# A change to a kernel

A Trainium2 kernel in Tile. Each change is traced through the code before it is run; then its result is given, and at the end why.

## The inputs

From the reference program:

~~~python
kernel_name = 'mk_metaformer_d2_conv_nhwc96_c05b38'
~~~

The reference program's inputs, by name, type and shape:

~~~text
x: float32 [8, 128, 128, 96]
L0_conv_w1: float32 [192, 96]
L0_conv_soa1_scale: float32 [1]
L0_conv_soa1_bias: float32 [1]
L0_conv_cw0: float32 [16, 9, 192, 2]
L0_conv_cw1: float32 [8, 4, 192, 2]
L0_conv_cw2: float32 [24, 13, 192, 2]
L0_conv_sp_w: float32 [48, 96]
L0_conv_bn_gamma: float32 [48]
L0_conv_bn_beta: float32 [48]
L0_conv_bn_mean: float32 [48]
L0_conv_bn_var: float32 [48]
L0_conv_fc1: float32 [36, 144]
L0_conv_mlp_scale: float32 [1]
L0_conv_mlp_bias: float32 [1]
L0_conv_fc2: float32 [576, 36]
L0_conv_w2: float32 [96, 192]
L0_ffn_W1: float32 [384, 96]
L0_ffn_b1: float32 [384]
L0_ffn_W2: float32 [96, 384]
L0_ffn_b2: float32 [96]
L1_conv_w1: float32 [192, 96]
L1_conv_soa1_scale: float32 [1]
L1_conv_soa1_bias: float32 [1]
L1_conv_cw0: float32 [16, 9, 192, 2]
L1_conv_cw1: float32 [8, 4, 192, 2]
L1_conv_cw2: float32 [24, 13, 192, 2]
L1_conv_sp_w: float32 [48, 96]
L1_conv_bn_gamma: float32 [48]
L1_conv_bn_beta: float32 [48]
L1_conv_bn_mean: float32 [48]
L1_conv_bn_var: float32 [48]
L1_conv_fc1: float32 [36, 144]
L1_conv_mlp_scale: float32 [1]
L1_conv_mlp_bias: float32 [1]
L1_conv_fc2: float32 [576, 36]
L1_conv_w2: float32 [96, 192]
L1_ffn_W1: float32 [384, 96]
L1_ffn_b1: float32 [384]
L1_ffn_W2: float32 [96, 384]
L1_ffn_b2: float32 [96]
~~~

## The kernel

This version passes the check below.

~~~python
from contextlib import ExitStack
import numpy as np
import concourse.bass as bass
import concourse.tile as tile
from concourse import mybir
from concourse._compat import with_exitstack
from concourse.masks import make_identity
F32 = mybir.dt.float32
F16 = mybir.dt.float16
F8 = mybir.dt.float8e5
AF = mybir.ActivationFunctionType
ALU = mybir.AluOpType
AX = mybir.AxisListType
PSUM = bass.MemoryType.PSUM
DRAM = bass.MemoryType.DRAM
B, H, W, C = 8, 128, 128, 96
M = 2 * C
NS = 3
SC = 48
RHID = 36
HID = 4 * C
NKW = W // 2 + 1
HH = H // 2
SCALES = ((16, 9), (8, 4), (24, 13))
NHS = sum(h for h, _ in SCALES)
NWS = sum(w for _, w in SCALES)
NG = 2 * NHS
GP = 112
RG = 8
RH = RG // 2
NRG = H // RG
KC = 4
NKC = NKW // KC
UM = 48
NA, NY = 3, 8
LAG = 2
WE = M + SC
SPECTRAL = (
    ("P", 0, 3), ("F", 0, 2), ("F", 6, -1), ("P", 3, 1), ("F", 2, 0), ("P", 4, 0), ("F", 1, 1),
    ("F", 3, 0), ("P", 5, 0), ("P", 1, 2), ("F", 4, 0), ("P", 6, 0), ("F", 5, 0), ("P", 2, 2),
    ("P", 7, 0),
)
SPATIAL = (
    ("S", 0, 3), ("S", 1, 2), ("S", 4, 0), ("S", 3, 1), ("S", 5, 0), ("S", 2, 2), ("S", 6, 0),
    ("S", 7, -1),
)
LAYER_INS = (
    "conv_w1", "conv_soa1_scale", "conv_soa1_bias", "cw", "conv_sp_w", "conv_bn_gamma",
    "conv_bn_beta", "conv_bn_mean", "conv_bn_var", "conv_fc1", "conv_mlp_scale",
    "conv_mlp_bias", "conv_fc2", "conv_w2", "ffn_W1", "ffn_b1", "ffn_W2", "ffn_b2",
)
def _cubic(t, a=-0.75):
    t = abs(t)
    if t <= 1.0:
        return (a + 2) * t**3 - (a + 3) * t**2 + 1.0
    if t < 2.0:
        return a * t**3 - 5 * a * t**2 + 8 * a * t - 4 * a
    return 0.0
def _resize_mat(old, new):
    m = np.zeros((new, old), np.float32)
    for j in range(new):
        s = j * (old - 1) / (new - 1)
        f = int(np.floor(s))
        for k in range(-1, 3):
            m[j, min(max(f + k, 0), old - 1)] += _cubic(s - (f + k))
    return m
def _constants():
    n = np.arange(128)
    ang = 2 * np.pi * ((n[:, None] * n[None, :]) % 128) / 128
    cos, sin = np.cos(ang), np.sin(ang)
    f = np.concatenate([cos[:, :65], -sin[:, 1:64]], 1) / 128
    fwd, inv = [], []
    for p in range(2):
        c, s = cos[:HH, p::2], sin[:HH, p::2]
        fwd.append(np.block([[c, -s], [s, c]]))
        inv.append(np.block([[c.T, s.T], [-s.T, c.T]]))
    d = np.concatenate([cos[:65], -sin[1:64]], 0) * 2 / 128
    d[0] /= 2
    d[64] /= 2
    rh = np.concatenate([_resize_mat(h, H) for h, _ in SCALES], 1).T
    rh = np.concatenate([rh[:, 0::2], rh[:, 1::2]], 1)
    rh2 = np.zeros((GP, 128))
    rh2[:NHS] = rh
    rh2[64:] = rh
    rw = np.concatenate([_resize_mat(w, NKW) for _, w in SCALES], 1).T
    mask = np.zeros((GP, NS))
    at = 0
    for s, (h, _) in enumerate(SCALES):
        for ri in range(2):
            mask[64 * ri + at : 64 * ri + at + h, s] = 1
        at += h
    made = dict(dft=f, fwd=np.stack(fwd, 1), inv=np.stack(inv, 1), idft=d, rh=rh2, rw=rw, mask=mask)
    return {k: np.ascontiguousarray(v, dtype=np.float32) for k, v in made.items()}
def _bc(ap, n):
    p, a = ap.shape
    return ap.unsqueeze(2).to_broadcast([p, a, n])
def _bc_mid(ap, n):
    p, a = ap.shape
    return ap.unsqueeze(1).to_broadcast([p, n, a])
@with_exitstack
def metaformer_kernel(ctx: ExitStack, tc: tile.TileContext, x, cst, layers, out):
    nc = tc.nc
    mm = nc.tensor.matmul
    dram = ctx.enter_context(tc.tile_pool(name="dram", bufs=1, space=DRAM))
    const = ctx.enter_context(tc.tile_pool(name="const", bufs=1))
    pp = ctx.enter_context(tc.tile_pool(name="psum", bufs=4, space=PSUM))
    def bank2(name):
        return pp.tile([128, 2, 512], F32, name=name, tag="d")
    ident = const.tile([128, 128], F32, name="ident")
    make_identity(nc, ident)
    kt = {}
    for k, v in cst.items():
        kt[k] = const.tile(list(v.shape), F32, name=f"k_{k}")
        nc.sync.dma_start(kt[k], v)
    ones = const.tile([128, 128], F32, name="ones")
    nc.vector.memset(ones, 1.0)
    mid = [dram.tile([W, H, C], F32, name=f"mid{b}") for b in range(B)]
    u_d = [dram.tile([NKW, GP, M], F32, name=f"u_d{l}") for l in range(len(layers))]
    a_d = [dram.tile([128, HH, 2, M], F32, name=f"a_d{i}") for i in range(NA)]
    y_d = [dram.tile([128, HH, 2, C], F32, name=f"y_d{i}") for i in range(NY)]
    def small_filters(us, l, p):
        pad = us.tile([NKW, GP - 2 * NHS, M], F32, name="pad", bufs=1)
        nc.gpsimd.memset(pad, 0.0)
        nc.sync.dma_start(u_d[l][:, NHS:64, :], pad)
        cws = []
        for m0 in range(0, M, UM):
            cw = us.tile([NWS, UM, NG], F32, name=f"cw{m0}", bufs=1)
            nc.sync.dma_start(cw, p["cw"][:, m0 : m0 + UM, :])
            cws.append(cw)
        for ri in range(2):
            u = us.tile([NKW, NHS, M], F32, name="u")
            for m0 in range(0, M, 16):
                ps = bank2("ps_u")[:NKW]
                for j in range(2):
                    m1 = (m0 + 8 * j) % UM
                    mm(
                        ps[:, j, : 8 * NHS].rearrange("p (m n) -> p m n", n=NHS),
                        kt["rw"],
                        cws[m0 // UM][:, m1 : m1 + 8, ri * NHS : (ri + 1) * NHS],
                        start=True,
                        stop=True,
                    )
                for j in range(2):
                    dst = u[:, :, m0 + 8 * j : m0 + 8 * j + 8].rearrange("p n m -> p m n")
                    o = ps[:, j, : 8 * NHS].rearrange("p (m n) -> p m n", n=NHS)
                    if j:
                        nc.vector.tensor_copy(dst, o)
                    else:
                        nc.scalar.copy(dst, o)
            nc.sync.dma_start(u_d[l][:, 64 * ri : 64 * ri + NHS, :], u)
    def prepare(us, l, p):
        wt = {}
        def load(name, shape, view, pool=us):
            t = pool.tile(shape, F32, name=f"{name}_{l}" if pool is const else name)
            nc.sync.dma_start(t, view)
            return t
        def kept(name, shape, dtype=F32):
            wt[name] = const.tile(shape, dtype, name=f"{name}_{l}")
            return wt[name]
        def row(v, n):
            return v.partition_broadcast(n)
        K1 = C + 1
        gam = load("gam", [K1, SC], row(p["conv_bn_gamma"], K1))
        bet = load("bet", [K1, SC], row(p["conv_bn_beta"], K1))
        bmu = load("bmu", [K1, SC], row(p["conv_bn_mean"], K1))
        bva = load("bva", [K1, SC], row(p["conv_bn_var"], K1))
        bns = us.tile([K1, SC], F32, name="bns")
        t0 = us.tile([K1, SC], F32, name="bn_t0")
        nc.vector.tensor_scalar(bva, bva, 1e-5, None, ALU.add)
        nc.scalar.activation(t0, bva, AF.Sqrt)
        nc.vector.reciprocal(bns, t0)
        nc.vector.tensor_tensor(t0, bns, bns, ALU.mult)
        nc.vector.tensor_tensor(t0, t0, bva, ALU.mult)
        nc.vector.tensor_scalar(t0, t0, -0.5, 1.5, ALU.mult, ALU.add)
        nc.vector.tensor_tensor(bns, bns, t0, ALU.mult)
        nc.vector.tensor_tensor(bns, bns, gam, ALU.mult)
        nc.vector.tensor_tensor(t0, bmu, bns, ALU.mult)
        raw = us.tile([C, WE], F32, name="raw")
        nc.sync.dma_start(raw[:, :M], p["conv_w1"])
        spw = load("spw", [C, SC], p["conv_sp_w"])
        nc.vector.tensor_tensor(raw[:, M:], spw, bns[:C], ALU.mult)
        fc1g = load("fc1g", [C, RHID], p["conv_fc1"][:C, :])
        fc1s = load("fc1s", [SC, RHID], p["conv_fc1"][C:, :])
        cen = us.tile([C, C], F32, name="cen")
        nc.vector.tensor_scalar(cen, ident[:C, :C], -1.0 / C, None, ALU.add)
        ps = bank2("ps_w")
        mm(ps[:C, 0, :WE], cen, raw, start=True, stop=True)
        mm(ps[:C, 1, :RHID], cen, fc1g, start=True, stop=True)
        w1 = kept("w1", [K1, WE])
        nc.scalar.copy(w1[:C], ps[:C, 0, :WE])
        nc.vector.memset(w1[C:], 0.0)
        nc.vector.tensor_tensor(w1[C:, M:], bet[C:], t0[C:], ALU.subtract)
        nc.scalar.mul(kept("fc1g", [C, RHID]), ps[:C, 1, :RHID], 1.0 / (H * W))
        nc.scalar.mul(kept("fc1s", [SC, RHID]), fc1s, 1.0 / (H * W))
        nc.sync.dma_start(kept("fc2", [RHID, NS * M]), p["conv_fc2"])
        nc.sync.dma_start(kept("mlp_s", [RHID, 1]), row(p["conv_mlp_scale"], RHID))
        nc.sync.dma_start(kept("mlp_b", [RHID, 1]), row(p["conv_mlp_bias"], RHID))
        soa_s = load("soa_s", [128, 1], row(p["conv_soa1_scale"], 128))
        nc.vector.tensor_scalar(kept("dft", [128, 128]), kt["dft"], soa_s, None, ALU.mult)
        dc = kept("dc", [HH, 1])
        nc.sync.dma_start(dc, row(p["conv_soa1_bias"], HH))
        nc.vector.tensor_scalar(dc, dc, 2.0, None, ALU.mult)
        nc.sync.dma_start(kept("w2a", [128, C]), p["conv_w2"][:128, :])
        w2b = kept("w2b", [128, 2 * C])
        nc.vector.memset(w2b, 0.0)
        for i in range(2):
            nc.sync.dma_start(w2b[64 * i : 64 * i + 64, i * C : (i + 1) * C], p["conv_w2"][128:, :])
        def quantised(name, shape, view):
            t = us.tile(shape, F32, name=f"{name}_f")
            nc.sync.dma_start(t, view)
            q = kept(f"{name}_q", shape, F8)
            nc.vector.tensor_copy(q, t, saturate=False)
            return q
        quantised("f1", [C, HID], p["ffn_W1"])
        quantised("f2", [128, HID // 128, C], p["ffn_W2"].rearrange("(k p) c -> p k c", p=128))
        b1q = quantised("b1", [128, HID // 128], p["ffn_b1"].rearrange("(k p) -> p k", p=128))
        b2q = quantised("b2", [128, C], p["ffn_b2"].partition_broadcast(128))
        nc.vector.tensor_copy(kept("b1", [128, HID // 128]), b1q)
        nc.vector.tensor_copy(kept("b2", [128, C], F16), b2q)
        return wt
    with tc.tile_pool(name="us", bufs=2) as us:
        wts = [prepare(us, l, p) for l, p in enumerate(layers)]
        for l, p in enumerate(layers):
            small_filters(us, l, p)
    xTs = [const.tile([C + 1, RG, 128], F32, name=f"xT{i}") for i in range(2)]
    for t in xTs:
        nc.vector.memset(t[C:], 1.0)
    ab = ctx.enter_context(tc.tile_pool(name="ab", bufs=2))
    def rows(ap, g):
        return ap.rearrange("w (s h) c -> w s h c", s=2)[:, :, g * RH : (g + 1) * RH, :]
    def row_stats(xt, eps, tag, want_mean):
        st = ab.tile([128, RG, 6], F32, name=f"st_{tag}")
        for j in range(RG):
            nc.vector.bn_stats(st[:, j, :], xt[:, j, :])
        me, qe, mo, qo = (st[:, :, i] for i in (1, 2, 4, 5))
        dm = ab.tile([128, RG], F32, name=f"dm_{tag}")
        nc.vector.tensor_tensor(dm, me, mo, ALU.subtract)
        mean = None
        if want_mean:
            mean = ab.tile([128, RG], F32, name=f"mean_{tag}")
            nc.vector.scalar_tensor_tensor(mean, dm, 0.5, mo, ALU.mult, ALU.add)
        nc.vector.scalar_tensor_tensor(dm, dm, 0.25, dm, ALU.mult, ALU.mult)
        var = ab.tile([128, RG], F32, name=f"var_{tag}")
        nc.vector.scalar_tensor_tensor(var, qe, C * eps, qo, ALU.add, ALU.add)
        nc.vector.scalar_tensor_tensor(var, var, 1.0 / C, dm, ALU.mult, ALU.add)
        std = ab.tile([128, RG], F32, name=f"std_{tag}")
        nc.scalar.activation(std, var, AF.Sqrt)
        return var, std, mean
    def inverse_std(var, std, tag):
        rs = ab.tile([128, RG], F32, name=f"rs_{tag}")
        nc.vector.reciprocal(rs, std)
        nc.vector.scalar_tensor_tensor(std, rs, -0.5, var, ALU.mult, ALU.mult)
        nc.vector.tensor_tensor(std, std, rs, ALU.mult)
        nc.vector.scalar_tensor_tensor(rs, std, 1.5, rs, ALU.add, ALU.mult)
        return rs
    class Job:
        def __init__(self, l, b):
            self.l, self.b, self.wt = l, b, wts[l]
            self.n = l * B + b
            self.src = x[b] if l == 0 else mid[b]
            self.dst = out[b] if l == len(layers) - 1 else mid[b]
            self.a, self.y = a_d[self.n % NA], y_d[self.n % NY]
    def pixels(jb, g):
        wt = jb.wt
        xt = ab.tile([128, 2, RH, C], F32, name="xt", bufs=3)
        nc.sync.dma_start(xt, rows(jb.src, g))
        yield
        if g == 0:
            jb.gs = ab.tile([C, NRG], F32, name="gs")
            jb.acc = ab.tile([128, 4, SC], F32, name="acc")
        xt = xt.rearrange("p s h c -> p (s h) c")
        var, std, _ = row_stats(xt, 1e-6, "a", False)
        yield
        rs = inverse_std(var, std, "a")
        xn = ab.tile([128, RG, C], F32, name="xn_a")
        nc.gpsimd.tensor_tensor(xn, xt, _bc(rs, C), ALU.mult)
        yield
        pt = bank2("pt_a").rearrange("p a (r t) -> p (a r) t", t=128)[:C]
        for j in range(RG):
            nc.tensor.transpose(pt[:, j, :], xn[:, j, :], ident)
        xT = xTs[g % 2]
        nc.scalar.activation(xT[:C], pt, AF.Copy, accum_out=jb.gs[:, g : g + 1])
        yield
        eos = []
        for i in range(0, RH, 2):
            pw = bank2("pw")[:, :, : 2 * WE]
            for s in range(2):
                for j in range(2):
                    o = pw[:, s, j * WE : (j + 1) * WE]
                    mm(o, xT[:, s * RH + i + j, :], wt["w1"], start=True, stop=True)
            r = ab.tile([128, 2, 2, WE], F32, name="r")
            nc.scalar.activation(r.rearrange("p s j c -> p s (j c)"), pw, AF.Relu)
            xs = ab.tile([128, 2, 2, M], F32, name="xs")
            pv = pw.rearrange("p s (j c) -> p s j c", c=WE)
            nc.vector.tensor_tensor(xs, pv[:, :, :, :M], r[:, :, :, :M], ALU.mult)
            rc = r[:, :, :, M:].rearrange("p s j c -> p (s j) c")
            eo = ab.tile([128, 2, 2, M], F32, name="eo")
            nc.gpsimd.tensor_tensor(eo[:, 0], xs[:, 0], xs[:, 1], ALU.add)
            nc.gpsimd.tensor_tensor(eo[:, 1], xs[:, 0], xs[:, 1], ALU.subtract)
            if g == 0 and i == 0:
                nc.gpsimd.tensor_copy(jb.acc, rc)
            else:
                nc.gpsimd.tensor_tensor(jb.acc, jb.acc, rc, ALU.add)
            eos.append(eo)
            yield
        at = ab.tile([128, RH, 2, M], F32, name="at")
        for i in range(0, RH, 2):
            pa = bank2("pa")[:, :, : 2 * M].rearrange("p e (j m) -> p e j m", m=M)
            for e in range(2):
                mm(pa[:, e], wt["dft"], eos[i // 2][:, e], start=True, stop=True)
            nc.scalar.copy(at[:, i : i + 2].rearrange("p j e m -> p e j m"), pa)
            if i + 2 < RH:
                yield
        nc.sync.dma_start(jb.a[:, g * RH : (g + 1) * RH], at)
        if g == NRG - 1:
            gate(jb)
        yield
    def gate(jb):
        wt = jb.wt
        gsum = ab.tile([C, 1], F32, name="gsum")
        nc.vector.tensor_reduce(gsum, jb.gs, AX.X, ALU.add)
        sacc = ab.tile([128, SC], F32, name="sacc")
        nc.vector.tensor_reduce(sacc, jb.acc.rearrange("p r s -> p s r"), AX.X, ALU.add)
        ps = bank2("ps_g")
        mm(ps[:SC, 0, 0:1], sacc, ones[:, 0:1], start=True, stop=True)
        ssum = ab.tile([SC, 1], F32, name="ssum")
        nc.vector.tensor_copy(ssum, ps[:SC, 0, 0:1])
        ph = ps[:RHID, 1, 0:1]
        mm(ph, wt["fc1g"], gsum, start=True, stop=False)
        mm(ph, wt["fc1s"], ssum, start=False, stop=True)
        hr = ab.tile([RHID, 1], F32, name="hr")
        hm = ab.tile([RHID, 1], F32, name="hm")
        nc.vector.tensor_scalar(hr, ph, 0.0, None, ALU.max)
        nc.vector.scalar_tensor_tensor(hm, hr, wt["mlp_s"], hr, ALU.mult, ALU.mult)
        nc.vector.tensor_tensor(hm, hm, wt["mlp_b"], ALU.add)
        hb = ab.tile([RHID, GP], F32, name="hb")
        nc.vector.tensor_scalar(hb, ones[:RHID, :GP], hm, None, ALU.mult)
        pl = bank2("pl")[:GP]
        mm(pl[:, 0, : 2 * M], hb, wt["fc2"][:, : 2 * M], start=True, stop=True)
        mm(pl[:, 1, :M], hb, wt["fc2"][:, 2 * M :], start=True, stop=True)
        lg = ab.tile([GP, NS, M], F32, name="lg", bufs=1)
        nc.scalar.copy(lg[:, :2, :], pl[:, 0, : 2 * M].rearrange("p (a b) -> p a b", b=M))
        nc.scalar.copy(lg[:, 2, :], pl[:, 1, :M])
        mx = ab.tile([GP, M], F32, name="mx", bufs=1)
        nc.vector.tensor_tensor(mx, lg[:, 0, :], lg[:, 1, :], ALU.max)
        nc.vector.tensor_tensor(mx, mx, lg[:, 2, :], ALU.max)
        nc.vector.tensor_tensor(lg, lg, _bc_mid(mx, NS), ALU.subtract)
        nc.scalar.activation(lg, lg, AF.Exp)
        den = mx
        nc.vector.tensor_tensor(den, lg[:, 0, :], lg[:, 1, :], ALU.add)
        nc.vector.tensor_tensor(den, den, lg[:, 2, :], ALU.add)
        nc.vector.reciprocal(den, den)
        rw = ab.tile([GP, M], F32, name="rw")
        nc.vector.tensor_scalar(rw, lg[:, 0, :], kt["mask"][:, 0:1], None, ALU.mult)
        for s in (1, 2):
            nc.vector.scalar_tensor_tensor(
                rw, lg[:, s, :], kt["mask"][:, s : s + 1], rw, ALU.mult, ALU.add
            )
        nc.vector.tensor_tensor(rw, rw, den, ALU.mult)
        jb.rw = rw
    def kws(k):
        return KC if k < NKC - 1 else KC + 1
    def frequencies(jb, k):
        wt = jb.wt
        n, k0 = kws(k), k * KC
        al = ab.tile([128, KC + 1, 2 * M], F32, name="al")
        ut = ab.tile([GP, KC + 1, M], F32, name="ut")
        av = jb.a.rearrange("k h e m -> h k (e m)")
        nc.sync.dma_start(al[:64, :n], av[:, k0 : k0 + n])
        lo, hi = (1 if k == 0 else 0), min(n, KC)
        if k == 0:
            nc.gpsimd.memset(al[64:, 0, :], 0.0)
        if n > KC:
            nc.gpsimd.memset(al[64:, KC, :], 0.0)
        nc.sync.dma_start(al[64:, lo:hi], av[:, 64 + k0 + lo : 64 + k0 + hi])
        nc.sync.dma_start(ut[:, :n], u_d[jb.l][k0 : k0 + n].rearrange("k n m -> n k m"))
        yield
        nc.gpsimd.tensor_tensor(ut[:, :n], ut[:, :n], _bc_mid(jb.rw, n), ALU.mult)
        if k == 0:
            nc.vector.tensor_scalar(al[:HH, 0, :M], al[:HH, 0, :M], wt["dc"], None, ALU.add)
        yield
        xfs = []
        for j in range(0, n, 2):
            u = min(2, n - j)
            sl = [(i, 0, j + i, 0, 128) for i in range(u)]
            sl += [(u, 64 * i, j + i, 128, 64) for i in range(u)]
            py = bank2("py").rearrange("p a (b e k) -> p (a b) e k", e=2, k=128)
            pf = bank2("pf")
            for e in range(2):
                for t, p0, jj, m0, nm in sl:
                    mm(
                        py[p0 : p0 + nm, t, e, :],
                        al[:, jj, e * M + m0 : e * M + m0 + nm],
                        kt["fwd"][:, e, :],
                        start=True,
                        stop=True,
                    )
            for t, p0, jj, m0, nm in sl:
                for i in range(2):
                    mm(
                        pf[p0 : p0 + nm, i, t * 128 : (t + 1) * 128],
                        ut[64 * i : 64 * i + NHS, jj, m0 : m0 + nm],
                        kt["rh"][64 * i : 64 * i + NHS, :],
                        start=True,
                        stop=True,
                    )
            cf = ab.tile([128, 2, 3, 128], F32, name="cf")
            pr = ab.tile([128, 2, 6, 2, HH], F32, name="pr")
            xf = ab.tile([128, 3, 2, 128], F32, name="xf", bufs=3)
            yv = py.rearrange("p t e (r k) -> p (t e) r k", k=HH)
            xv = xf.rearrange("p t e f -> p (t e) f")
            for t0, t1, q in ((0, 3, 128),) if u == 2 else ((0, 1, 128), (1, 2, 64)):
                cv = cf[:q, :, t0:t1, :].rearrange("p r t f -> p r (t f)")
                nc.scalar.copy(cv, pf[:q, :, t0 * 128 : t1 * 128])
                cr, ci = (cv[:, i, :].rearrange("p (t k) -> p t k", k=HH) for i in range(2))
                te = slice(2 * t0, 2 * t1)
                p0, p1, yq = pr[:q, 0, te], pr[:q, 1, te], yv[:q, te]
                crb = cr.unsqueeze(2).to_broadcast([q, 2 * (t1 - t0), 2, HH])
                nc.vector.tensor_tensor(p0, yq, crb, ALU.mult)
                nc.vector.scalar_tensor_tensor(
                    p1[:, :, 0, :], yq[:, :, 1, :], -1.0, ci, ALU.mult, ALU.mult
                )
                nc.vector.tensor_tensor(p1[:, :, 1, :], yq[:, :, 0, :], ci, ALU.mult)
                nc.gpsimd.tensor_tensor(
                    xv[:q, te],
                    p0.rearrange("p t r k -> p t (r k)"),
                    p1.rearrange("p t r k -> p t (r k)"),
                    ALU.add,
                )
            xfs.append((j, u, xf))
            if j + u != n - 1:
                yield
        zt = ab.tile([128, 2, (KC + 1) * C], F32, name="zt")
        for j, u, xf in xfs:
            pz = bank2("pz")
            for e in range(2):
                o = pz[:, e, :]
                kb = 64 * u
                mm(o[:, : u * C], xf[:kb, u, e, :], wt["w2b"][:kb, : u * C], start=True, stop=False)
                for t in range(u):
                    mm(
                        o[:, t * C : (t + 1) * C],
                        xf[:, t, e, :],
                        wt["w2a"],
                        start=False,
                        stop=t == u - 1,
                    )
            nc.scalar.copy(zt[:, :, j * C : (j + u) * C], pz[:, :, : u * C])
            if j + u != n - 1:
                yield
        pi = bank2("pi")
        for e in range(2):
            mm(pi[:, e, : n * C], kt["inv"][:, e, :], zt[:, e, : n * C], start=True, stop=True)
        yo = ab.tile([128, (KC + 1) * C], F32, name="yo")
        nc.scalar.copy(yo[:, : n * C], pi[:, 0, : n * C])
        yt = ab.tile([128, KC + 1, 2, C], F32, name="yt")
        for s, op in enumerate((ALU.add, ALU.subtract)):
            nc.vector.tensor_tensor(
                yt[:, :n, s, :],
                yo[:, : n * C].rearrange("p (k c) -> p k c", c=C),
                pi[:, 1, : n * C].rearrange("p (k c) -> p k c", c=C),
                op,
            )
        yv = jb.y.rearrange("k h s c -> h k (s c)")
        lo, hi = (1 if k == 0 else 0), min(n, KC)
        yi = yt.rearrange("p k s c -> p k (s c)")
        nc.sync.dma_start(yv[:, k0 : k0 + n], yi[:64, :n])
        nc.sync.dma_start(yv[:, 64 + k0 + lo : 64 + k0 + hi], yi[64:, lo:hi])
        yield
    def tokens(jb, g):
        wt = jb.wt
        v = ab.tile([128, RH, 2, C], F32, name="v", bufs=3)
        nc.sync.dma_start(v, jb.y[:, g * RH : (g + 1) * RH])
        xr = ab.tile([128, 2, RH, C], F32, name="xr", bufs=4)
        nc.sync.dma_start(xr, rows(jb.src, g))
        yield
        pr = bank2("ps_r")
        for s in range(2):
            mm(
                pr[:, s, : RH * C].rearrange("p (h c) -> p h c", c=C),
                kt["idft"],
                v[:, :, s, :],
                start=True,
                stop=True,
            )
        xv = xr.rearrange("p s h c -> p s (h c)")
        nc.vector.tensor_tensor(xv, pr[:, :, : RH * C], xv, ALU.add)
        x8 = xr.rearrange("p s h c -> p (s h) c")
        var, std, mean = row_stats(x8, 1e-5, "c", True)
        yield
        rs = inverse_std(var, std, "c")
        xn = ab.tile([128, RG, C], F32, name="xn_c")
        for j in range(RG):
            nc.vector.tensor_scalar(
                xn[:, j, :], x8[:, j, :], mean[:, j : j + 1], rs[:, j : j + 1],
                ALU.subtract, ALU.mult,
            )
        yield
        pt = bank2("pt_c")[:C]
        for j in range(RG):
            nc.tensor.transpose(pt[:, j // 4, (j % 4) * 128 : (j % 4 + 1) * 128], xn[:, j, :], ident)
        xq = ab.tile([C, 2, 512], F8, name="xq")
        nc.scalar.activation(xq, pt, AF.Copy, saturate=False)
        yield
        h8 = ab.tile([128, 3, 1024], F8, name="h8")
        for k in range(3):
            pm = bank2("pm")
            fk = wt["f1_q"][:, k * 128 : (k + 1) * 128]
            for s in range(2):
                mm(pm[:, s, :], fk, xq[:, s, :], start=True, stop=True)
            y16 = ab.tile([128, 2, 512], F16, name="y16", bufs=3)
            nc.scalar.copy(y16, pm)
            a16 = ab.tile([128, 2, 512], F16, name="a16", bufs=3)
            nc.vector.tensor_scalar(a16, y16, wt["b1"][:, k : k + 1], 0.0, ALU.add, ALU.max)
            nc.gpsimd.tensor_copy(
                h8[:, k, :].rearrange("p (a b) -> p a b", a=2), a16, saturate=False
            )
            yield
        po = bank2("po")
        for j in range(RG):
            for k in range(3):
                mm(
                    po[:, j // 4, (j % 4) * C : (j % 4 + 1) * C],
                    h8[:, k, j * 128 : (j + 1) * 128],
                    wt["f2_q"][:, k, :],
                    start=k == 0,
                    stop=k == 2,
                )
        o16 = ab.tile([128, RG, C], F16, name="o16")
        nc.scalar.copy(o16.rearrange("p (a b) c -> p a (b c)", a=2), po[:, :, : RH * C])
        nc.vector.tensor_tensor(o16, o16, _bc_mid(wt["b2"], RG), ALU.add)
        y = ab.tile([128, 2, RH, C], F32, name="y")
        nc.gpsimd.tensor_tensor(y.rearrange("p s h c -> p (s h) c"), x8, o16, ALU.add)
        nc.sync.dma_start(rows(jb.dst, g), y)
        yield
    stages = {"P": pixels, "F": frequencies, "S": tokens}
    def run(jobs, offset, table):
        at = {}
        n = NRG * len(jobs)
        for t in range(-3, n + max(offset.values()) + 3):
            for stage, step, ahead in table:
                i = t - offset[stage] + ahead
                if not 0 <= i < n:
                    continue
                if step == 0:
                    at[stage, i] = stages[stage](jobs[i // NRG], i % NRG)
                next(at[stage, i])
    for l in range(len(layers)):
        jobs = [Job(l, b) for b in range(B)]
        run(jobs, {"P": 0, "F": NRG + LAG}, SPECTRAL)
        run(jobs, {"S": 0}, SPATIAL)
def kernel(**inputs):
    import concourse.bacc as _bacc
    from concourse.bass_utils import run_bass_kernel_spmd as _run
    nc = _bacc.Bacc("TRN2", target_bir_lowering=False, num_devices=1)
    arrays = {}
    def give(name, a):
        a = np.ascontiguousarray(a)
        arrays[f"in_{name}_dram"] = a
        dt = mybir.dt.from_np(a.dtype)
        return nc.dram_tensor(f"in_{name}_dram", a.shape, dt, kind="ExternalInput").ap()
    x = give("x", np.asarray(inputs["x"]).transpose(0, 2, 1, 3))
    cst = {k: give(f"c_{k}", v) for k, v in _constants().items()}
    layers = []
    for l in range(2):
        p = {}
        for name in LAYER_INS:
            if name == "cw":
                cw = np.zeros((NWS, M, 2, NHS), np.float32)
                hs = ws = 0
                for s, (h, w) in enumerate(SCALES):
                    v = np.asarray(inputs[f"L{l}_conv_cw{s}"])
                    cw[ws : ws + w, :, :, hs : hs + h] = v.transpose(1, 2, 3, 0)
                    hs, ws = hs + h, ws + w
                a = cw.reshape(NWS, M, NG)
            else:
                a = np.asarray(inputs[f"L{l}_{name}"]).T
            p[name] = give(f"L{l}_{name}", a)
        layers.append(p)
    out = nc.dram_tensor("out_0_dram", (B, W, H, C), F32, kind="ExternalOutput").ap()
    with tile.TileContext(nc) as tc:
        metaformer_kernel(tc, x, cst, layers, out)
    r = _run(nc, [arrays], core_ids=[0])
    return np.ascontiguousarray(r.results[0]["out_0_dram"].transpose(0, 2, 1, 3))
~~~

## The check

Each version is built for the chip and then run in the instruction-level simulator with its race detector on. The run must end, and the outputs must be finite and agree with the reference within bounds. A version can fail by a data race, a semaphore race, a deadlock, NaN or inf, wrong values, a read of memory that it has not written, or a refusal by the build. The simulator fills memory that was never written with NaN and refuses most reads of bytes that still belong to an earlier tile. Tile gives a tile its slot at its first write; tiles of one tag take their slots in the order in which the code first writes them, while other ready work may be reordered; a deadlock over slots is found when the kernel is built. The race detector takes semaphore waits and drains, with what follows from them, as order. Queue order serves between TensorE's matmuls and transposes, except in the row-tile case below; on another engine it does not order a compute instruction's write after an earlier compute instruction's read, whatever the distance. It also counts as data races, when nothing orders them, two engines on one PSUM bank and 32-partition quadrant, reads included; two matmuls from different row tiles of one tiling mode into one bank and quadrant; and two Pool instructions in which different Q7 cores both read or both write the same 16 partitions, the cores being counted from each operand's start partition. A wait on an engine's compute instruction covers its earlier compute instructions. Most reads of SBUF or PSUM bytes last written under another tensor's name are refused, padding included.

## Change 1, to the kernel above

~~~diff
--- before.py
+++ after.py
@@ -32,17 +32,14 @@
 KC = 4
 NKC = NKW // KC
 UM = 48
-NA, NY = 3, 8
+NA, NY = 3, 3
 LAG = 2
 WE = M + SC
-SPECTRAL = (
-    ("P", 0, 3), ("F", 0, 2), ("F", 6, -1), ("P", 3, 1), ("F", 2, 0), ("P", 4, 0), ("F", 1, 1),
-    ("F", 3, 0), ("P", 5, 0), ("P", 1, 2), ("F", 4, 0), ("P", 6, 0), ("F", 5, 0), ("P", 2, 2),
-    ("P", 7, 0),
-)
-SPATIAL = (
-    ("S", 0, 3), ("S", 1, 2), ("S", 4, 0), ("S", 3, 1), ("S", 5, 0), ("S", 2, 2), ("S", 6, 0),
-    ("S", 7, -1),
+TICK = (
+    ("P", 0, 3), ("F", 0, 2), ("S", 0, 3),
+    ("F", 6, -1), ("P", 3, 1), ("S", 4, 0), ("F", 2, 0), ("S", 3, 1), ("P", 4, 0), ("S", 5, 0), ("F", 1, 1),
+    ("F", 3, 0), ("P", 5, 0), ("S", 6, 0), ("P", 1, 2), ("F", 4, 0), ("P", 6, 0), ("S", 1, 2), ("F", 5, 0), ("S", 7, 0), ("P", 2, 2),
+    ("S", 2, 2), ("P", 7, 0),
 )
 LAYER_INS = (
     "conv_w1", "conv_soa1_scale", "conv_soa1_bias", "cw", "conv_sp_w", "conv_bn_gamma",
@@ -534,21 +531,18 @@
         nc.sync.dma_start(rows(jb.dst, g), y)
         yield
     stages = {"P": pixels, "F": frequencies, "S": tokens}
-    def run(jobs, offset, table):
-        at = {}
-        n = NRG * len(jobs)
-        for t in range(-3, n + max(offset.values()) + 3):
-            for stage, step, ahead in table:
-                i = t - offset[stage] + ahead
-                if not 0 <= i < n:
-                    continue
-                if step == 0:
-                    at[stage, i] = stages[stage](jobs[i // NRG], i % NRG)
-                next(at[stage, i])
-    for l in range(len(layers)):
-        jobs = [Job(l, b) for b in range(B)]
-        run(jobs, {"P": 0, "F": NRG + LAG}, SPECTRAL)
-        run(jobs, {"S": 0}, SPATIAL)
+    offset = {"P": 0, "F": NRG + LAG, "S": 2 * (NRG + LAG) + 2}
+    jobs = [Job(l, b) for l in range(len(layers)) for b in range(B)]
+    at = {}
+    n = NRG * len(jobs)
+    for t in range(-3, n + offset["S"] + 3):
+        for stage, step, ahead in TICK:
+            i = t - offset[stage] + ahead
+            if not 0 <= i < n:
+                continue
+            if step == 0:
+                at[stage, i] = stages[stage](jobs[i // NRG], i % NRG)
+            next(at[stage, i])
 def kernel(**inputs):
     import concourse.bacc as _bacc
     from concourse.bass_utils import run_bass_kernel_spmd as _run
~~~

### Trace

1. The diff, hunk by hunk.
 - Constants: `NA, NY = 3, 3`. The y_d list shrinks from 8 DRAM tiles to 3, so `self.n % NY` picks other slots. `SPECTRAL` and `SPATIAL` are merged into `TICK`.
 - Driver: `run` and its two calls per layer are gone. One loop covers 16 jobs (2 layers × 8), with offsets P=0, F=NRG+LAG=18, S=2·18+2=38, n=256, and t from -3 to 296.
 - No stage body, tile shape, pool or `bufs` value is altered.

2. Does each generator get exactly as many `next` calls as it has yields?
 - Pixels: load, stats, xn, transpose, two in the eo loop, one in the at loop (only i=0 satisfies `i + 2 < RH`), final: 8. TICK has P0..P7.
 - Frequencies, n=4: load, scale, then j=0 and j=2 both yield (2≠3, 4≠3), the same two in the pz loop, final: 7. For k=15, n=5: j=0 yields, j=2 gives 4==n-1 and does not, j=4 yields. Again 7, for F0..F6.
 - Tokens: load, ps_r, xn, xq, three k trips, final: 8, for S0..S7.
 No StopIteration, and nothing is left unfinished.

3. Are the steps of one generator called in ascending order? The tick of a step is i + offset - ahead.
 - P0 at i-3, P1 and P2 at i-2 (in that TICK order), P3 at i-1, P4..P7 at i.
 - F0 at i+16, F1 at i+17, F2, F3, F4, F5 at i+18 in list order, F6 at i+19.
 - S0 at i+35, S1 and S2 at i+36 (S1 is listed before S2), S3 at i+37, S4, S5, S6, S7 at i+38 in list order.
 All ascend. The `at` entry is made at step 0, and last use is S7 of i=255 at t=293, inside the range. First trip t=-3 runs P0 of i=0; all others fall outside `0 <= i < n`.

4. a_d: F0 of job m reads every h row of `jb.a` for its own k columns, so all of P must be written in the trace before. The last at-DMA is P7 of i=16m+15 at tick 16m+15. The first F0 is at 16m+16. Reuse by job m+3 begins at tick 16m+48, while the last F0 read of m is at 16m+31. Three slots suffice in code order, and Tile's access history orders the actual DMAs.

5. `jb.rw`: `gate(jb)` runs in P7 at tick 16m+15 and F1 first reads it at 16m+17. Its last read is 16m+32. With bufs=2, the tile of job m+2 is first written at 16m+47. The attribute exists before use and the slot is free.

6. y_d is where the reduced count matters. `v` reads `jb.y[:, g * RH ...]`, all 128 partitions, so all 16 F groups of the job must precede it. F6 of i=16m+15 falls at 16m+34; S0 of i=16m at 16m+35. One tick of margin, no stale or unwritten read. Does slot reuse overwrite early? Last S0 read of job m: 16m+50. First F6 write of job m+3: 16m+48+19=16m+67. Middle trip, m=7: complete at 146, reads 147 to 162, overwritten by job 10 from 179. Three slots hold.

7. Layer boundary: job 8+b reads `mid[b]`, which formerly had the whole layer-0 run before it. P0 of i=128+16b falls at 125+16b. S7 of job b's last group (i=16b+15) falls at 16b+53. For b=0, 53 against 125; for b=7, 165 against 237. Both the write `nc.sync.dma_start(rows(jb.dst, g), y)` and the read through `rows(jb.src, g)` name a pool DRAM tile, so Tile records the RAW. Same-queue DMA order would not serve by itself, since the Trainium skill's DMA page says completion is not FIFO; the semaphore Tile generates for the dependence does. Layer 1 writes `out`, so mid is never overwritten.

8. Weights: `self.wt = wts[l]` and `u_d[jb.l]` are per job. During the overlap, P of layer 1 and S of layer 0 use separately named const tiles. xTs alternate by g%2 and 16 is even, so consecutive i across jobs still alternate.

9. SBUF slots in the new S order.
 - xr, bufs=4: written at i+35, last used in S7 at i+38; tile i+4 comes at i+39. Free before its successor in code order.
 - v, bufs=3: last used S1 at i+36, replaced at i+38.
 - st_c, dm_c, mean_c, var_c, std_c, rs_c: made and consumed in tick i+36.
 - xn_c: S2 at i+36, S3 at i+37; the next S2 follows that S3.
 - xq, bufs=2: written in S3 at i+37, read through S6 at i+38. S3 of i+1 lies between S4 and S5 of i and takes the other slot; i+2 comes at i+39.
 - h8: S4 to S7 within one tick. y16 and a16 stay within a step.
 No first write waits for a reader that depends on it, so no cycle of slots appears.

10. gs and acc, bufs=2: gs of job m+1 is first written in P3 at 16m+15, before the gate's read at P7, and uses the second slot. Job m+2's is at 16m+31. acc starts at 16(m+1), after the gate. The P and F subsequence of TICK equals SPECTRAL, so xf, al, ut and zt keep their pattern.

11. PSUM: tag "d", four tiles of two banks, 8 banks in all. Is any tile held across a yield? pt_a, pw, pa, ps_g, pl, py, pf, pz, pi, ps_r, pt_c, pm and po are all evacuated before the next yield. The greatest number live together in a step is two (py and pf). Interleaving S between P and F adds none. New neighbours occupy separate live tiles, hence separate banks, so no collision and no `first_mm` clearing another group's bits, which the Trainium skill's PSUM page places at bank × quadrant. The pf halves from rows 0 and 64 go to banks i=0 and 1.

12. Pool and space: the Pool instructions are the same, now with P, F and S neighbours writing distinct tags. Tag set and sizes of ab are unchanged, since the one pool already served all three stages; DRAM use shrinks. ScalarE function mixing costs table loads only. y_d indices 0..2 lie within its list.

13. Weighing: no step count, slot lifetime or DRAM order fails. The riskiest new access is `nc.sync.dma_start(v, jb.y[...])`, one tick after the last F6, closed by `offset` S = 2·(NRG+LAG)+2 together with Tile's dependence on the y_d tile; next is P's read of mid, with 72 ticks of margin. The forecast is that the version passes with finite, matching outputs.

Verdict before the run: it passes the check (chance of passing: 90 in 100).

### Result

The version passed the check. It also gave the right result on a Trainium2 chip.

## Why change 1 passed

A near version produced NaN or inf:

~~~text
NonfiniteError: y_d0_97 has 13056 nan elements, 13.28125%
~~~

From that version to this one:

~~~diff
--- before.py
+++ after.py
@@ -532,5 +532,5 @@
         yield
     stages = {"P": pixels, "F": frequencies, "S": tokens}
-    offset = {"P": 0, "F": NRG + LAG, "S": 2 * (NRG + LAG)}
+    offset = {"P": 0, "F": NRG + LAG, "S": 2 * (NRG + LAG) + 2}
     jobs = [Job(l, b) for l in range(len(layers)) for b in range(B)]
     at = {}
~~~

The place that could most easily break is the first token load of an image, `nc.sync.dma_start(v, jb.y[:, g * RH : (g + 1) * RH])`. It reads all 128 partitions, so every frequency group of that job must already be written in code order. Tile makes a read wait only for writes issued before it in the code.

F6 of group k runs at tick 16m+k+19: 16m+33 for k=14 and 16m+34 for k=15. `"S": 2 * (NRG + LAG) + 2` is 38, so S0 of the first group runs at 16m+35, after both.

In the near version the offset is 36 and S0 runs at 16m+33. `TICK` lists `("S", 0, 3)` before `("F", 6, -1)`, so both groups are still missing. Group 14 writes rows 56 to 59 and 120 to 123. Group 15 writes 60 to 64 and 124 to 127. That is 17 rows of 128, 13.28125%, and 17·4·2·96 = 13056 elements, exactly the message.

The rule comes from the code's issue order and the check's NaN fill. Three y_d slots also hold: job m is last read at 16m+50, and job m+3 first writes at 16m+67.

The trace in hindsight. The forecast was right. Step 6 decided it: it set the last F6 at 16m+34 against the first S0 at 16m+35 and checked slot reuse at 16m+67. Step 6 leaves out that `TICK` puts S0 before F6 within a tick, so an offset of 37 would place the first load ahead of group 15's write; 38 is the smallest offset that works with this table (37 not run). The pass settles the open doubts over the 16-job overlap, the mid tiles read 72 ticks after their last write, the slot order of xr and xq, and the shared PSUM tag. The chip run agrees on the values.

To carry over. When separate passes are merged into one software pipeline, compute the tick of the producer's last write and of the consumer's first whole-buffer read, including their order inside one tick, and then the tick at which a reduced ring of buffers is overwritten.
